# Expert weight loading and splitting moved into the first tiles of the main pipeline, and expert indices read in batches on the tensor engine

A Trainium2 kernel in raw Bass, reviewed for correctness before it was run.

## The reference

~~~python
import numpy as np
import jax
import jax.numpy as jnp
def _softmax(x, axis=-1):
    return jax.nn.softmax(x, axis=axis)
def _gelu(x):
    return jax.nn.gelu(x, approximate=True)
def _silu(x):
    return jax.nn.silu(x)
def _sigmoid(x):
    return jax.nn.sigmoid(x)
def _layernorm(x, axis=-1, eps=1e-05):
    m = jnp.mean(x, axis=axis, keepdims=True)
    v = jnp.var(x, axis=axis, keepdims=True)
    return (x - m) / jnp.sqrt(v + eps)
def _scatter_add(tgt, idx, src, axis=0):
    return tgt.at[idx].add(src)
def _segment_sum(src, seg, n):
    return jax.ops.segment_sum(src, seg, n)
kernel_name = 'mk_xattn_ffn_d1_seqx_r4_3cdfb0'
def setup_inputs(seed: int=0):
    np.random.seed(seed)
    _w = jnp.asarray
    def _rec_inputs():
        import jax
        import jax.numpy as jnp
        _rk = jax.random.key(seed)
        x = 7.22e-05 + 1 * jax.random.normal(jax.random.fold_in(_rk, 1), (128, 128, 256), jnp.float32)
        _lenS = 128 - jax.random.randint(jax.random.fold_in(_rk, 7), (128,), 0, max(1, 128 // 4) + 1, jnp.int32)
        _lenS2 = 128 - jax.random.randint(jax.random.fold_in(_rk, 8), (128,), 0, max(1, 128 // 4) + 1, jnp.int32)
        _ctx_1024P = jax.random.normal(jax.random.fold_in(_rk, 11), (128, 16, 256), jnp.float32)
        _ctx_1024c = jax.random.dirichlet(jax.random.fold_in(_rk, 511), 0.3 * jnp.ones((16,), jnp.float32), (128, 128))
        _ctx_1024t = jnp.einsum('bsk,bkd->bsd', _ctx_1024c, _ctx_1024P)
        _ctx_1024t = _ctx_1024t * jax.lax.rsqrt(jnp.mean(jnp.square(_ctx_1024t)) + 1e-12) * 0.953939
        ctx_1024 = 4.13588e-05 + 0.999923 * (_ctx_1024t + 0.3 * jax.random.normal(jax.random.fold_in(_rk, 611), (128, 128, 256), jnp.float32))
        return (x, ctx_1024)
    x, ctx_1024 = _rec_inputs()
    def _L0_xattn_setup():
        import jax, jax.numpy as jnp
        import numpy as np
        H = 16
        def _forward(queries, keys, values, Wq, bq, Wk, bk, Wv, bv, Wo, bo):
            N, L, _ = queries.shape
            q = (queries @ Wq + bq).reshape(N, L, H, -1)
            k = (keys @ Wk + bk).reshape(N, L, H, -1)
            v = (values @ Wv + bv).reshape(N, L, H, -1)
            qp = jax.nn.elu(q) + 1.0
            kp = jax.nn.elu(k) + 1.0
            D = qp.shape[-1]
            K = v.shape[-1]
            def step(sums, inp):
                q_t, k_t, v_t = inp
                sums = sums + jnp.einsum('bhd,bhk->bhdk', k_t, v_t)
                out_t = jnp.einsum('bhdk,bhd->bhk', sums, q_t)
                return (sums, out_t)
            init = jnp.zeros((N, H, D, K), qp.dtype)
            xs = (jnp.swapaxes(qp, 0, 1), jnp.swapaxes(kp, 0, 1), jnp.swapaxes(v, 0, 1))
            _, res = jax.lax.scan(step, init, xs)
            res = jnp.swapaxes(res, 0, 1)
            Z = jnp.cumsum(qp, axis=1)
            out = (res / Z).reshape(N, L, -1)
            return out @ Wo + bo
        key = jax.random.key(seed)
        ks = jax.random.split(key, 8)
        N, L, dm = (4, 512, 256)
        scale = 0.02
        rn = lambda k, shape: jax.random.normal(k, shape, dtype=jnp.float32)
        return {'queries': rn(ks[0], (N, L, dm)), 'keys': rn(ks[1], (N, L, dm)), 'values': rn(ks[2], (N, L, dm)), 'Wq': rn(ks[3], (dm, dm)) * scale, 'bq': jnp.zeros((dm,), jnp.float32), 'Wk': rn(ks[4], (dm, dm)) * scale, 'bk': jnp.zeros((dm,), jnp.float32), 'Wv': rn(ks[5], (dm, dm)) * scale, 'bv': jnp.zeros((dm,), jnp.float32), 'Wo': rn(ks[6], (dm, dm)) * scale, 'bo': jnp.zeros((dm,), jnp.float32)}
    _L0_xattn_all = _L0_xattn_setup()
    _L0_xattn_in = {k: v for k, v in _L0_xattn_all.items() if k in ('Wq', 'bq', 'Wk', 'bk', 'Wv', 'bv', 'Wo', 'bo')}
    del _L0_xattn_all
    def _L0_ffn_setup():
        import jax, jax.numpy as jnp
        import numpy as np
        B, S, H, E = (8, 1024, 256, 8)
        TEMPERATURE = 1.0
        key = jax.random.key(seed)
        ks = jax.random.split(key, 7)
        s_h = 1.0 / np.sqrt(H).astype(np.float32)
        s_h2 = 1.0 / np.sqrt(H // 2).astype(np.float32)
        return {'hidden_states': jax.random.normal(ks[0], (B, S, H), jnp.float32), 'W1': jax.random.normal(ks[1], (H, H // 2), jnp.float32) * s_h, 'b1': jnp.zeros((H // 2,), jnp.float32), 'W2': jax.random.normal(ks[2], (H // 2, E), jnp.float32) * s_h2, 'b2': jnp.zeros((E,), jnp.float32), 'expert_W': jax.random.normal(ks[3], (E, H, H), jnp.float32) * s_h, 'expert_b': jax.random.normal(ks[4], (E, H), jnp.float32)}
    _L0_ffn_all = _L0_ffn_setup()
    _L0_ffn_in = {k: v for k, v in _L0_ffn_all.items() if k in ('W1', 'b1', 'W2', 'b2', 'expert_W', 'expert_b')}
    del _L0_ffn_all
    return {'x': x, 'ctx_1024': ctx_1024, 'L0_xattn_Wq': _L0_xattn_in['Wq'], 'L0_xattn_bq': _L0_xattn_in['bq'], 'L0_xattn_Wk': _L0_xattn_in['Wk'], 'L0_xattn_bk': _L0_xattn_in['bk'], 'L0_xattn_Wv': _L0_xattn_in['Wv'], 'L0_xattn_bv': _L0_xattn_in['bv'], 'L0_xattn_Wo': _L0_xattn_in['Wo'], 'L0_xattn_bo': _L0_xattn_in['bo'], 'L0_ffn_W1': _L0_ffn_in['W1'], 'L0_ffn_b1': _L0_ffn_in['b1'], 'L0_ffn_W2': _L0_ffn_in['W2'], 'L0_ffn_b2': _L0_ffn_in['b2'], 'L0_ffn_expert_W': _L0_ffn_in['expert_W'], 'L0_ffn_expert_b': _L0_ffn_in['expert_b']}
def reference(x, ctx_1024, L0_xattn_Wq, L0_xattn_bq, L0_xattn_Wk, L0_xattn_bk, L0_xattn_Wv, L0_xattn_bv, L0_xattn_Wo, L0_xattn_bo, L0_ffn_W1, L0_ffn_b1, L0_ffn_W2, L0_ffn_b2, L0_ffn_expert_W, L0_ffn_expert_b):
    import jax
    import jax.numpy as jnp
    def _L0_xattn_ref(queries, keys, values, Wq, bq, Wk, bk, Wv, bv, Wo, bo):
        import jax, jax.numpy as jnp
        import numpy as np
        H = 16
        def _forward(queries, keys, values, Wq, bq, Wk, bk, Wv, bv, Wo, bo):
            N, L, _ = queries.shape
            q = (queries @ Wq + bq).reshape(N, L, H, -1)
            k = (keys @ Wk + bk).reshape(N, L, H, -1)
            v = (values @ Wv + bv).reshape(N, L, H, -1)
            qp = jax.nn.elu(q) + 1.0
            kp = jax.nn.elu(k) + 1.0
            D = qp.shape[-1]
            K = v.shape[-1]
            def step(sums, inp):
                q_t, k_t, v_t = inp
                sums = sums + jnp.einsum('bhd,bhk->bhdk', k_t, v_t)
                out_t = jnp.einsum('bhdk,bhd->bhk', sums, q_t)
                return (sums, out_t)
            init = jnp.zeros((N, H, D, K), qp.dtype)
            xs = (jnp.swapaxes(qp, 0, 1), jnp.swapaxes(kp, 0, 1), jnp.swapaxes(v, 0, 1))
            _, res = jax.lax.scan(step, init, xs)
            res = jnp.swapaxes(res, 0, 1)
            Z = jnp.cumsum(qp, axis=1)
            out = (res / Z).reshape(N, L, -1)
            return out @ Wo + bo
        return _forward(queries, keys, values, Wq, bq, Wk, bk, Wv, bv, Wo, bo)
    def _L0_ffn_ref(hidden_states, W1, b1, W2, b2, expert_W, expert_b):
        import jax, jax.numpy as jnp
        import numpy as np
        B, S, H, E = (8, 1024, 256, 8)
        TEMPERATURE = 1.0
        h = jax.nn.relu(jnp.einsum('bsh,hf->bsf', hidden_states, W1) + b1)
        logits = jnp.einsum('bsf,fe->bse', h, W2) + b2
        probs = jax.nn.softmax(logits / TEMPERATURE, axis=-1)
        sel = jnp.argmax(probs, axis=-1)
        out = jnp.zeros_like(hidden_states)
        for e in range(E):
            mask = (sel == e)[..., None].astype(hidden_states.dtype)
            xe = hidden_states * mask
            ye = jnp.einsum('bsh,hd->bsd', xe, expert_W[e]) + expert_b[e]
            out = out + ye * mask
        return out
    x = x + _L0_xattn_ref(_layernorm(x, axis=-1), ctx_1024, ctx_1024, L0_xattn_Wq, L0_xattn_bq, L0_xattn_Wk, L0_xattn_bk, L0_xattn_Wv, L0_xattn_bv, L0_xattn_Wo, L0_xattn_bo)
    x = x + _L0_ffn_ref(_layernorm(x, axis=-1), L0_ffn_W1, L0_ffn_b1, L0_ffn_W2, L0_ffn_b2, L0_ffn_expert_W, L0_ffn_expert_b)
    return x
_drawn_inputs = setup_inputs
def setup_inputs(seed=0):
    import zlib
    import numpy as np
    out = dict(_drawn_inputs(seed))
    spreads = {'L0_xattn_bq': (0.0, 0.1),
     'L0_xattn_bk': (0.0, 0.1),
     'L0_xattn_bv': (0.0, 0.1),
     'L0_xattn_bo': (0.0, 0.1),
     'L0_ffn_b1': (0.0, 0.1),
     'L0_ffn_b2': (0.0, 0.1)}
    factors = {}
    for name, (base, spread) in spreads.items():
        noise = np.random.default_rng([zlib.crc32(name.encode()), seed]).standard_normal(out[name].shape)
        drawn = base * np.exp(spread * noise) if base else spread * noise
        out[name] = jnp.asarray(drawn.astype(out[name].dtype))
    for name, factor in factors.items():
        out[name] = (out[name] * factor).astype(out[name].dtype)
    return out
~~~

## The kernel before

This version passed the check below.

Parts that the change does not touch are left out, as marked.

~~~python
import concourse.bass as bass
from concourse import mybir
from contextlib import ExitStack
F32 = mybir.dt.float32
F32R = mybir.dt.float32r
BF16 = mybir.dt.bfloat16
U32 = mybir.dt.uint32
I32 = mybir.dt.int32
ALU = mybir.AluOpType
ACT = mybir.ActivationFunctionType
def build(nc, x, ctx, wq, bq, wk, bk, wv, bv, wo, bo, w1, b1, w2, b2, we, be, out):
    TILES, P, D = x.shape
    KC = D // P
    E = we.shape[0]
    FF = w1.shape[1]
    C = 32
    NCH = P // C
    PAIRS = D // C
    HD = C // 2
    EPS = 1e-5
    TOKENS = TILES * P
    CAP = TOKENS + P
    SPARE = E * CAP
    ROW = D + 4
    MEAN, RSTD, TOKEN = D, D + 2, D + 3
    NOBODY = 1 << 20
    SLOTS = TILES + E
    STAGES = 5
    RING = 8
    WEIGHTS = 16 * (4 + E + 3 + 6)
    POOL_MADE = 18
    MADE = KC + 8
    FILL_STEPS = E + 4 + 3 * (E - 1) + 4
    with ExitStack() as stack:
        def sb(name, shape, dt=F32):
            return stack.enter_context(nc.sbuf_tensor(name, shape, dt))
        def bank(name):
            return stack.enter_context(nc.psum_tensor(name, [P, 512], F32))
        def sem(name):
            return stack.enter_context(nc.semaphore(name))
        buckets = nc.dram_tensor("buckets", (SPARE + P, ROW), F32, kind="Internal").ap()
        ident = sb("ident", [P, P])
        tri = sb("tri", [P, P])
        before = sb("before", [P, P], BF16)
        ones = sb("ones", [P, P], BF16)
        chunk_mask = sb("chunk_mask", [P, 2 * PAIRS, C])
        head_sel = sb("head_sel", [P, 2])
# ... lines 48 to 50 left out
        tokens = sb("tokens", [P, TILES], U32)
        pad_row = sb("pad_row", [P, ROW])
        pad_at = sb("pad_at", [P, E])
        multiples = sb("multiples", [1, TILES])
        slot_no = sb("slot_no", [1, SLOTS])
        zero_u = sb("zero_u", [P, 1], U32)
        bias_qkv = sb("bias_qkv", [P, 3 * D])
        bias_o = sb("bias_o", [P, D])
        bias_1 = sb("bias_1", [FF, 1])
        bias_2 = sb("bias_2", [P, E])
        stage_w = sb("stage_w", [P, KC, E, D])
        wqkv_hi = sb("wqkv_hi", [P, KC, 3 * D], F32R)
        wqkv_lo = sb("wqkv_lo", [P, KC, 3 * D], F32R)
        wo_hi = sb("wo_hi", [P, KC, D], F32R)
        wo_lo = sb("wo_lo", [P, KC, D], F32R)
        we_hi = sb("we_hi", [P, KC, E, D], F32R)
        we_lo = sb("we_lo", [P, KC, E, D], F32R)
        be_hi = sb("be_hi", [1, E, D], F32R)
        be_lo = sb("be_lo", [1, E, D], F32R)
        stage_be = sb("stage_be", [1, E, D])
        ones_row = sb("ones_row", [1, P], F32R)
        stage_small = sb("stage_small", [P, KC, 4 * D])
        w1_sb = sb("w1_sb", [P, KC, FF])
        w2_sb = sb("w2_sb", [FF, E])
        x_in = sb("x_in", [P, 2, D])
# ... lines 76 to 124 left out
        jump = sb("jump", [1, E])
        step_row = sb("step_row", [1, SLOTS])
        slot_e = sb("slot_e", [1, SLOTS])
        slot_row = sb("slot_row", [1, SLOTS])
        slot_used = sb("slot_used", [1, SLOTS])
        expert_of = sb("expert_of", [1, SLOTS], I32)
        row_of = sb("row_of", [1, SLOTS], I32)
        rows2 = sb("rows2", [P, RING, ROW])
        x3n = sb("x3n", [P, 2, D])
        x3_hi = sb("x3_hi", [P, 2, D], F32R)
        x3_lo = sb("x3_lo", [P, 2, D], F32R)
        sums = sb("sums", [P, RING, D])
        token = sb("token", [P, RING], U32)
        b_xc = bank("b_xc")
        b_qk = bank("b_qk")
        b_v = bank("b_v")
        b_sc = bank("b_sc")
        b_st = bank("b_st")
        b_y = bank("b_y")
        b_z = bank("b_z")
        b_o = bank("b_o")
        s_wld = sem("s_wld")
        s_cst = sem("s_cst")
        s_hi = sem("s_hi")
        s_const = sem("s_const")
        s_x = [sem("s_x0"), sem("s_x1")]
        s_ctx = [sem("s_ctx0"), sem("s_ctx1")]
        s_bucket = [sem("s_bucket0"), sem("s_bucket1")]
        s_pad = sem("s_pad")
        s_spare = sem("s_spare")
        s_st1 = sem("s_st1")
        s_mv1 = sem("s_mv1")
        s_ve1 = sem("s_ve1")
        s_rstd1 = sem("s_rstd1")
        s_xn = sem("s_xn")
        s_xb = sem("s_xb")
        s_t1 = sem("s_t1")
        s_xch = sem("s_xch")
# ... lines 163 to 208 left out
        s_fill = sem("s_fill")
        s_rows2 = [sem(f"s_rows2_{r}") for r in range(RING)]
        s_outs = [sem(f"s_outs{r}") for r in range(RING)]
        s_x3n = sem("s_x3n")
        s_x3T = sem("s_x3T")
# ... lines 214 to 225 left out
        def slot(t):
            return t[1] % 2
        def schedule(eng, step):
            def one(i, u, live):
                step(*((i, u - k) if live(k) else None for k in range(STAGES)))
            lead = STAGES + STAGES % 2
            for j in range(lead):
                one(j // 2, j % 2, lambda k: j - k >= 0)
            with eng.Fori(lead // 2, TILES // 2, 1) as i:
                for u in range(2):
                    one(i, u, lambda k: True)
            for j in range(TILES, TILES + STAGES - 1):
                one(j // 2, j % 2, lambda k: j - k < TILES)
        def tile_no(t):
            return 2 * t[0] + t[1] if isinstance(t[0], int) else TILES
        def of(dram, t):
            return dram.rearrange("(i u) p n -> i u p n", u=2)[bass.ds(half(t), 1), slot(t), :, :]\
                .rearrange("o p n -> (o p) n")
        def m(t, per=1, k=0):
            i, d = t
            return RING * per * i + per * d + k
        def turn(t):
            i, d = t
            return i + d // RING
        def slot_schedule(eng, step):
            for j in range(RING):
                step(*((0, j - k) if j - k >= 0 else None for k in range(3)))
            with eng.Fori(1, SLOTS // RING, 1) as i:
                for u in range(RING):
                    step(*((i, u - k) for k in range(3)))
            for j in range(SLOTS, SLOTS + 2):
                step(*((j // RING, j % RING - k) if j - k < SLOTS else None for k in range(3)))
        def slot_no_of(t):
            return RING * t[0] + t[1] if isinstance(t[0], int) else SLOTS
        @block.sync
        def _(sp):
            for k, w in enumerate((wq, wk, wv, wo)):
                sp.dma_start(stage_small[:, :, k * D:(k + 1) * D],
                             w.rearrange("(k p) n -> p k n", p=P)).then_inc(s_wld, 16)
            sp.dma_start(w1_sb[:, :, :], w1.rearrange("(k p) n -> p k n", p=P)).then_inc(s_wld, 16)
            sp.dma_start(w2_sb[:, :], w2).then_inc(s_wld, 16)
            for k, b in enumerate((bq, bk, bv)):
                sp.dma_start(bias_qkv[:, k * D:(k + 1) * D],
                             b.rearrange("(o n) -> o n", o=1).to_broadcast((P, D))).then_inc(s_wld, 16)
            sp.dma_start(bias_o[:, :], bo.rearrange("(o n) -> o n", o=1).to_broadcast((P, D))).then_inc(s_wld, 16)
            sp.dma_start(bias_1[:, :], b1.rearrange("(n o) -> n o", o=1)).then_inc(s_wld, 16)
            sp.dma_start(bias_2[:, :], b2.rearrange("(o n) -> o n", o=1).to_broadcast((P, E))).then_inc(s_wld, 16)
            for e in range(E):
                sp.dma_start(stage_w[:, :, e, :], we[e, :, :].rearrange("(k p) n -> p k n", p=P)).then_inc(s_wld, 16)
            sp.dma_start(stage_be[:, :, :], be.rearrange("(o e) n -> o e n", o=1)).then_inc(s_wld, 16)
            sp.wait_ge(s_const, POOL_MADE)
            sp.dma_start(buckets[SPARE:SPARE + P, :], pad_row[:, :]).then_inc(s_spare, 16)
            def step(norm, project, attend, merge, route):
                if norm:
                    if tile_no(norm) >= 2:
                        sp.wait_ge(s_xb, n(norm, k=-1))
                        sp.wait_ge(s_xn, n(norm, k=-1))
                    sp.dma_start(x_in[:, slot(norm), :], of(x, norm)).then_inc(s_x[slot(norm)], 16)
                    if tile_no(norm) >= 2:
                        sp.wait_ge(s_t1, n(norm, k=-1))
                    sp.dma_start(ctx_in[:, slot(norm), :], of(ctx, norm)).then_inc(s_ctx[slot(norm)], 16)
            schedule(sp, step)
            for s in range(2):
                sp.wait_ge(s_bucket[s], 16 * (TILES // 2))
            sp.wait_ge(s_pad, 16 * E)
            sp.wait_ge(s_spare, 16)
            sp.wait_ge(s_fill, FILL_STEPS)
            def slot_step(load, transpose, multiply):
                if load:
                    r = load[1] % RING
                    first_row = sp.value_load(row_of[0:1, bass.ds(m(load), 1)], min_val=0, max_val=SPARE)
                    if slot_no_of(load) >= RING:
                        sp.wait_ge(s_outs[r], 16 * turn(load))
                    sp.dma_start(rows2[:, r, :], buckets[bass.ds(first_row, P), :]).then_inc(s_rows2[r], 16)
            slot_schedule(sp, slot_step)
        @block.gpsimd
        def _(pool):
            pool.memset(ident[:, :], 0.0).then_inc(s_const, 1)
            pool.memset(tri[:, :], 1.0).then_inc(s_const, 1)
            pool.memset(before[:, :], 1.0).then_inc(s_const, 1)
            pool.memset(ones[:, :], 1.0).then_inc(s_const, 1)
            pool.memset(neg_half[:, :], -0.5).then_inc(s_const, 1)
            pool.memset(eps_col[:, :], EPS).then_inc(s_const, 1)
            pool.memset(onehots[:, :], 0.0).then_inc(s_const, 1)
            pool.memset(pad_row[:, :], 0.0).then_inc(s_const, 1)
            pool.memset(zero_u[:, :], 0).then_inc(s_const, 1)
            pool.iota(iota8[:, :], pattern=[[1, E]], base=0, channel_multiplier=0,
                      allow_small_or_imprecise_dtypes=True).then_inc(s_const, 1)
            pool.iota(tokens[:, :], pattern=[[P, TILES]], base=0, channel_multiplier=1).then_inc(s_const, 1)
            pool.iota(pad_at[:, :], pattern=[[CAP, E]], base=0, channel_multiplier=1,
                      allow_small_or_imprecise_dtypes=True).then_inc(s_const, 1)
            pool.iota(multiples[:, :], pattern=[[P, TILES]], base=0, channel_multiplier=0,
                      allow_small_or_imprecise_dtypes=True).then_inc(s_const, 1)
            pool.iota(slot_no[:, :], pattern=[[1, SLOTS]], base=0, channel_multiplier=0,
                      allow_small_or_imprecise_dtypes=True).then_inc(s_const, 1)
            pool.wait_ge(s_const, 14)
            pool.affine_select(out=ident[:, :], in_=ident[:, :], compare_op=ALU.not_equal, fill=1.0,
                               base=0, pattern=[[-1, P]], channel_multiplier=1).then_inc(s_const, 1)
            pool.affine_select(out=tri[:, :], in_=tri[:, :], compare_op=ALU.is_ge, fill=0.0,
                               base=0, pattern=[[1, P]], channel_multiplier=-1).then_inc(s_const, 1)
            pool.affine_select(out=before[:, :], in_=before[:, :], compare_op=ALU.is_gt, fill=0.0,
                               base=0, pattern=[[1, P]], channel_multiplier=-1).then_inc(s_const, 1)
            pool.memset(pad_row[:, TOKEN:TOKEN + 1].bitcast(U32), NOBODY).then_inc(s_const, 1)
            pool.wait_ge(s_wld, WEIGHTS)
            def step(norm, project, attend, merge, route):
                if norm:
                    pool.wait_ge(s_mv1, n(norm, k=1))
# ... lines 333 to 348 left out
                if merge:
# ... lines 350 to 355 left out
                    pool.tensor_copy(row[:, slot(merge), TOKEN:TOKEN + 1].bitcast(U32),
                                     tokens[:, bass.ds(n(merge), 1)]).then_inc(s_token, 1)
                if route:
                    pool.wait_ge(s_place, n(route, k=1))
                    pool.wait_ge(s_token, n(route, k=1))
                    pool.tensor_tensor(onehots[:, :], onehots[:, :], onehot[:, :], ALU.add).then_inc(s_hots, 1)
                    pool.indirect_dma_start(buckets, bass.IndirectOffsetOnAxis(place[:, slot(route):slot(route) + 1], 0),
                                            row[:, slot(route), :], None).then_inc(s_bucket[slot(route)], 16)
            schedule(pool, step)
            pool.wait_ge(s_count, 3)
            for e in range(E):
                pool.indirect_dma_start(buckets, bass.IndirectOffsetOnAxis(pad_place[:, e:e + 1], 0),
                                        pad_row[:, :], None).then_inc(s_pad, 16)
            def slot_step(load, transpose, multiply):
                if multiply:
                    pool.wait_ge(s_sums, m(multiply, k=1))
                    pool.wait_ge(s_tok2, m(multiply, k=1))
                if load:
                    r = load[1] % RING
                    pool.wait_ge(s_rows2[r], 16 * turn(load) + 16)
                    pool.tensor_tensor(token[:, r:r + 1], rows2[:, r, TOKEN:TOKEN + 1].bitcast(U32), zero_u[:, :],
                                       ALU.add).then_inc(s_tok2, 1)
                if multiply:
                    r = multiply[1] % RING
                    pool.indirect_dma_start(out.rearrange("t p n -> (t p) n"),
                                            bass.IndirectOffsetOnAxis(token[:, r:r + 1], 0), sums[:, r, :], None,
                                            bounds_check=TOKENS - 1, oob_is_err=False).then_inc(s_outs[r], 16)
            slot_schedule(pool, slot_step)
            for r in range(RING):
                pool.wait_ge(s_outs[r], 16 * (SLOTS // RING))
        @block.scalar
        def _(act):
            act.preload_act_table_set("natural_log_exp_and_others")
            act.wait_ge(s_wld, WEIGHTS)
            act.activation(wqkv_hi[:, :, :], stage_small[:, :, 0:3 * D], ACT.Copy).then_inc(s_hi, 1)
            act.activation(wo_hi[:, :, :], stage_small[:, :, 3 * D:4 * D], ACT.Copy).then_inc(s_hi, 1)
            act.activation(be_hi[:, :, :], stage_be[:, :, :], ACT.Copy).then_inc(s_hi, 1)
            for k in range(KC):
                act.activation(we_hi[:, k, :, :], stage_w[:, k, :, :], ACT.Copy).then_inc(s_hi, 1)
            act.wait_ge(s_const, POOL_MADE)
            act.activation(ones_row[:, :], tri[0:1, :], ACT.Copy).then_inc(s_hi, 1)
            act.wait_ge(s_cst, MADE)
            def step(norm, project, attend, merge, route):
                if attend:
                    if tile_no(attend) >= 1:
                        act.wait_ge(s_rz, n(attend))
                    act.wait_ge(s_z, n(attend, k=1))
                    act.activation(z[:, :], b_z[:, 0:D], ACT.Copy).then_inc(s_zc, 1)
                    act.activation(z_ln[:, :], b_z[:, 0:D], ACT.Ln).then_inc(s_zc, 1)
                    act.wait_ge(s_zc, n(attend, 2, 2))
                    act.activation(z_inv[:, :], z_ln[:, :], ACT.Exp, scale=-1.0).then_inc(s_zinv, 1)
                if project:
                    act.wait_ge(s_qkb, n(project, k=1))
                    act.activation(qk_exp[:, :], qk[:, :], ACT.Exp).then_inc(s_exp, 1)
                if route:
                    act.wait_ge(s_x2T, n(route, k=1))
                    act.activation(x2_f[:, :], b_z[:, 0:D], ACT.Copy).then_inc(s_x2f, 1)
                if attend:
                    act.wait_ge(s_states, n(attend, k=1))
                    act.activation(state[C:2 * C, :, :], b_st[C:2 * C, 0:D].rearrange("p (a b) -> p a b", b=C),
                                   ACT.Copy).then_inc(s_state, 1)
                    act.activation(state[2 * C:P, :, :], b_st[2 * C:P, 0:D].rearrange("p (a b) -> p a b", b=C),
                                   ACT.Copy).then_inc(s_state, 1)
                if project:
                    act.activation(qk_pos[:, :], qk[:, :], ACT.Relu).then_inc(s_exp, 1)
                if route:
                    act.wait_ge(s_hid, n(route, k=1))
                    act.activation(hT[:, :], b_y[0:FF, 0:P], ACT.Relu, bias=bias_1[:, :]).then_inc(s_hT, 1)
                if norm:
                    act.wait_ge(s_t1, n(norm, k=1))
                    act.activation(xc_hi[:, :], b_xc[:, :], ACT.Copy).then_inc(s_xch, 1)
                if merge:
                    act.wait_ge(s_attT, n(merge, k=1))
                    act.activation(attT_hi[:, :], b_sc[:, 0:D], ACT.Copy).then_inc(s_ath, 1)
                if project:
                    act.wait_ge(s_qkT, n(project, k=1))
                    for h in range(2):
                        act.activation(qsel[:, slot(project), :, h, :], qkT[:, 0, :, :], ACT.Copy,
                                       scale=head_sel[:, h:h + 1]).then_inc(s_qsel, 1)
                if attend:
                    act.wait_ge(s_o, n(attend, k=1))
                    act.activation(res0[:, :, :],
                                   b_o[:, :].rearrange("p (a h b) -> p a h b", h=2, b=C)[:, :, 0, :],
                                   ACT.Copy, scale=head_sel[:, 0:1]).then_inc(s_res0, 1)
            schedule(act, step)
            def slot_step(load, transpose, multiply):
                if transpose:
                    act.wait_ge(s_x3T, m(transpose, k=1))
                    act.activation(x3_hi[:, transpose[1] % 2, :], (b_xc, b_sc)[transpose[1] % 2][:, 0:D],
                                   ACT.Copy).then_inc(s_x3h, 1)
            slot_schedule(act, slot_step)
        @block.vector
        def _(dve):
            dve.memset(head_sel[:, 0:1], 0.0).then_inc(s_cst, 1)
            dve.memset(head_sel[:, 1:2], 1.0).then_inc(s_cst, 1)
            dve.memset(one_e[:, :], 1.0).then_inc(s_cst, 1)
            dve.wait_ge(s_cst, 3)
            for c in range(NCH):
                dve.memset(head_sel[C * c:C * c + HD, 0:1], 1.0)
                last = dve.memset(head_sel[C * c:C * c + HD, 1:2], 0.0)
            last.then_inc(s_cst, 1)
            dve.wait_ge(s_const, POOL_MADE)
            for c in range(NCH):
                for h in range(2 * PAIRS):
                    last = dve.tensor_copy(chunk_mask[C * c:C * c + C, h, :], tri[C * c:C * c + C, C * c:C * c + C])
            last.then_inc(s_cst, 1)
            dve.wait_ge(s_hi, KC + 4)
            dve.tensor_tensor(wqkv_lo[:, :, :], stage_small[:, :, 0:3 * D], wqkv_hi[:, :, :].bitcast(F32),
                              ALU.subtract).then_inc(s_cst, 1)
            dve.tensor_tensor(wo_lo[:, :, :], stage_small[:, :, 3 * D:4 * D], wo_hi[:, :, :].bitcast(F32),
                              ALU.subtract).then_inc(s_cst, 1)
            dve.tensor_tensor(be_lo[:, :, :], stage_be[:, :, :], be_hi[:, :, :].bitcast(F32), ALU.subtract).then_inc(s_cst, 1)
            for k in range(KC):
                dve.tensor_tensor(we_lo[:, k, :, :], stage_w[:, k, :, :], we_hi[:, k, :, :].bitcast(F32),
                                  ALU.subtract).then_inc(s_cst, 1)
            dve.wait_ge(s_cst, MADE)
            def step(norm, project, attend, merge, route):
                if norm:
                    dve.wait_ge(s_x[slot(norm)], 16 * half(norm) + 16)
                    dve.bn_stats(st1[:, :], x_in[:, slot(norm), :]).then_inc(s_st1, 1)
                    dve.wait_ge(s_st1, n(norm, k=1))
                if route:
                    dve.wait_ge(s_rstd2, n(route, k=1))
                    dve.tensor_scalar(x2n[:, :], row[:, slot(route), 0:D], row[:, slot(route), MEAN:MEAN + 1],
                                      row[:, slot(route), RSTD:RSTD + 1], ALU.subtract, ALU.mult).then_inc(s_x2n, 1)
                if norm:
                    dve.bn_aggr(mv1[:, :], st1[:, :]).then_inc(s_mv1, 1)
                if project:
                    dve.wait_ge(s_qk, n(project, k=1))
                    dve.tensor_tensor(qk[:, :], b_qk[:, :], bias_qkv[:, 0:2 * D], ALU.add).then_inc(s_qkb, 1)
# ... lines 486 to 489 left out
                if norm:
                    dve.wait_ge(s_rstd1, n(norm, k=1))
                    if tile_no(norm) >= 1:
                        dve.wait_ge(s_t1, n(norm))
                    dve.tensor_scalar(xn[:, :], x_in[:, slot(norm), :], mv1[:, 0:1], rstd1[:, 0:1],
                                      ALU.subtract, ALU.mult).then_inc(s_xn, 1)
                if attend:
                    dve.wait_ge(s_sc, n(attend, k=1))
# ... lines 498 to 506 left out
                if merge:
                    dve.wait_ge(s_ath, n(merge, k=1))
                    dve.tensor_tensor(attT_lo[:, :], b_sc[:, 0:D], attT_hi[:, :].bitcast(F32), ALU.subtract).then_inc(s_atl, 1)
                if route:
                    dve.max(top[:, :], logits[:, :]).then_inc(s_pick, 1)
                    dve.wait_ge(s_pick, n(route, 3, 2))
                if project:
                    dve.wait_ge(s_qkp, n(project, k=1))
                    dve.transpose(qkT[:, :, :, :].rearrange("p q a b -> p (q a b)"), qkp[:, :]).then_inc(s_qkT, 1)
                if route:
                    dve.max_index(pick[:, :], top[:, :], logits[:, :]).then_inc(s_pick, 1)
                if norm:
                    dve.wait_ge(s_xch, n(norm, k=1))
                    dve.tensor_tensor(xc_lo[:, :], b_xc[:, :], xc_hi[:, :].bitcast(F32), ALU.subtract).then_inc(s_xcl, 1)
                if route:
                    if tile_no(route) >= 1:
                        dve.wait_ge(s_hots, n(route))
                    dve.wait_ge(s_pick, n(route, 3, 3))
                    dve.tensor_scalar(onehot[:, :], iota8[:, :], pick[:, 0:1], None, ALU.is_equal).then_inc(s_hot, 1)
                if merge:
                    dve.wait_ge(s_y, n(merge, k=1))
                    dve.wait_ge(s_xb, n(merge, k=1))
                    if tile_no(merge) >= 2:
                        dve.wait_ge(s_bucket[slot(merge)], 16 * half(merge))
                    dve.tensor_tensor(row[:, slot(merge), 0:D], b_y[:, 0:D], xb[:, slot(merge), :], ALU.add).then_inc(s_x1s, 1)
                    dve.wait_ge(s_x1s, n(merge, k=1))
                    dve.bn_stats(st2[:, :], row[:, slot(merge), 0:D]).then_inc(s_st2, 1)
                    dve.wait_ge(s_st2, n(merge, k=1))
                if attend:
                    dve.wait_ge(s_res0, n(attend, k=1))
                    dve.scalar_tensor_tensor(resT[:, :, :],
                                             b_o[:, :].rearrange("p (a h b) -> p a h b", h=2, b=C)[:, :, 1, :],
                                             head_sel[:, 1:2], res0[:, :, :], ALU.mult, ALU.add).then_inc(s_resT, 1)
                if merge:
                    dve.bn_aggr(row[:, slot(merge), MEAN:MEAN + 2], st2[:, :]).then_inc(s_mv2, 1)
                if attend:
                    dve.wait_ge(s_zprod, n(attend, k=1))
                    dve.scalar_tensor_tensor(rz[:, :], z_prod[:, :], 2.0, z_inv[:, :], ALU.subtract, ALU.mult,
                                             reverse0=True).then_inc(s_rz, 1)
                    dve.wait_ge(s_resT, n(attend, k=1))
                    dve.transpose(res[:, :], resT[:, :, :].rearrange("p a b -> p (a b)")).then_inc(s_res, 1)
                if route:
# ... lines 549 to 552 left out
                    dve.tensor_scalar(place[:, slot(route):slot(route) + 1], pick[:, 0:1], float(CAP), rank[:, 0:1],
                                      ALU.mult, ALU.add).then_inc(s_place, 1)
            schedule(dve, step)
            done = [0]
            def chain(ins):
# ... lines 558 to 564 left out
            for e in range(E):
                chain(dve.tensor_scalar(over[:, :], multiples[:, :], count[0:1, e:e + 1], None, ALU.is_lt, ALU.add,
                                        accum_out=fill[:, e:e + 1]))
            chain(dve.tensor_tensor_scan(fill_sum[:, :], one_e[:, :], fill[:, :], 0.0, ALU.mult, ALU.add))
            chain(dve.tensor_scalar(jump[:, :], fill[:, :], float(-P), float(CAP), ALU.mult, ALU.add))
            chain(dve.tensor_scalar(slot_row[:, :], slot_no[:, :], float(P), None, ALU.mult))
            chain(dve.memset(slot_e[:, :], 0.0))
            for e in range(E - 1):
# ... lines 573 to 582 left out
            assert done[0] == FILL_STEPS
            def slot_step(load, transpose, multiply):
                if transpose:
                    dve.wait_ge(s_x3h, m(transpose, k=1))
                    dve.tensor_tensor(x3_lo[:, transpose[1] % 2, :], (b_xc, b_sc)[transpose[1] % 2][:, 0:D],
                                      x3_hi[:, transpose[1] % 2, :].bitcast(F32), ALU.subtract).then_inc(s_x3l, 1)
                if load:
                    r = load[1] % RING
# ... lines 591 to 593 left out
                    dve.tensor_scalar(x3n[:, load[1] % 2, :], rows2[:, r, 0:D], rows2[:, r, MEAN:MEAN + 1],
                                      rows2[:, r, RSTD:RSTD + 1], ALU.subtract, ALU.mult).then_inc(s_x3n, 1)
                if multiply:
                    r = multiply[1] % RING
                    dve.wait_ge(s_prod, m(multiply, k=1))
                    if slot_no_of(multiply) >= RING:
                        dve.wait_ge(s_outs[r], 16 * turn(multiply))
                    dve.tensor_tensor(sums[:, r, :], (b_qk, b_v)[multiply[1] % 2][:, 0:D], rows2[:, r, 0:D],
                                      ALU.add).then_inc(s_sums, 1)
            slot_schedule(dve, slot_step)
        @block.tensor
        def _(pe):
            pe.wait_ge(s_const, POOL_MADE)
            pe.wait_ge(s_cst, MADE)
            pe.wait_ge(s_wld, WEIGHTS)
            def split_product(dst, lhs_hi, lhs_lo, rhs_hi, rhs_lo, last_of_group=True):
                parts = [(k, a, b) for k in range(KC) for a, b in
# ... lines 611 to 614 left out
            def rows(c):
                return slice(C * c, C * c + C)
            def step(norm, project, attend, merge, route):
                a = slot(attend) if attend else 0
                def score(pairs):
# ... lines 620 to 624 left out
                def attention(pairs):
# ... lines 626 to 632 left out
                    return last
                def project_to(dst, of_ctx, first):
                    at = D * of_ctx
                    return split_product(dst, lambda k: xc_hi[:, at + k * P:at + (k + 1) * P],
# ... lines 637 to 675 left out
                if route:
                    pe.wait_ge(s_x2f, n(route, k=1))
                    for k in range(KC):
                        last = pe.matmul(b_y[0:FF, 0:P], w1_sb[:, k, :], x2_f[:, k * P:(k + 1) * P],
                                         start=(k == 0), stop=(k == KC - 1))
                    last.then_inc(s_hid, 1)
                if norm:
                    pe.wait_ge(s_xn, n(norm, k=1))
                    pe.wait_ge(s_ctx[slot(norm)], 16 * half(norm) + 16)
                    for k in range(KC):
                        pe.transpose(b_xc[:, k * P:(k + 1) * P], xn[:, k * P:(k + 1) * P], ident[:, :])
                    for k in range(KC):
                        last = pe.transpose(b_xc[:, D + k * P:D + (k + 1) * P],
                                            ctx_in[:, slot(norm), k * P:(k + 1) * P], ident[:, :])
                    last.then_inc(s_t1, 1)
                if attend:
                    pe.wait_ge(s_state, n(attend, 2, 2))
                    if tile_no(attend) >= 1:
                        pe.wait_ge(s_resT, n(attend))
                    pe.wait_ge(s_scores, n(attend, k=1))
                if merge:
                    pe.wait_ge(s_att, n(merge, k=1))
                    for k in range(KC):
                        last = pe.transpose(b_sc[:, k * P:(k + 1) * P], att[:, k * P:(k + 1) * P], ident[:, :])
                    last.then_inc(s_attT, 1)
# ... lines 701 to 705 left out
                if merge:
                    pe.wait_ge(s_atl, n(merge, k=1))
                    split_product(b_y[:, 0:D],
                                  lambda k: attT_hi[:, k * P:(k + 1) * P], lambda k: attT_lo[:, k * P:(k + 1) * P],
                                  lambda k: wo_hi[:, k, :], lambda k: wo_lo[:, k, :]).then_inc(s_y, 1)
                if attend:
                    attention(range(PAIRS // 2, PAIRS)).then_inc(s_o, 1)
                if route:
                    pe.wait_ge(s_hot, n(route, k=1))
                    if project:
                        pe.wait_ge(s_vb, n(project, k=1))
                    if tile_no(route) >= 1:
                        pe.wait_ge(s_hots, n(route))
                    pe.matmul(b_v[:, D:D + E], before[:, :], onehot[:, :], start=True, stop=False)
                    pe.matmul(b_v[:, D:D + E], ones[:, :], onehots[:, :], start=False, stop=True).then_inc(s_ranked, 1)
            schedule(pe, step)
            pe.wait_ge(s_hots, TILES)
            pe.wait_ge(s_rank, TILES)
            pe.matmul(b_v[:, 0:E], ones[:, :], onehots[:, :], start=True, stop=True).then_inc(s_count, 1)
            pe.wait_ge(s_fill, FILL_STEPS)
            def slot_step(load, transpose, multiply):
                if transpose:
                    h = transpose[1] % 2
                    pe.wait_ge(s_x3n, m(transpose, k=1))
                    if slot_no_of(transpose) >= 2:
                        pe.wait_ge(s_x3l, m(transpose, k=-1))
                    for k in range(KC):
                        last = pe.transpose((b_xc, b_sc)[h][:, k * P:(k + 1) * P], x3n[:, h, k * P:(k + 1) * P], ident[:, :])
                    last.then_inc(s_x3T, 1)
                if multiply:
                    h = multiply[1] % 2
                    e = pe.value_load(expert_of[0:1, bass.ds(m(multiply), 1)], min_val=0, max_val=E - 1)
                    pe.wait_ge(s_x3l, m(multiply, k=1))
                    if slot_no_of(multiply) >= 2:
                        pe.wait_ge(s_sums, m(multiply, k=-1))
                    dst = (b_qk, b_v)[h][:, 0:D]
                    split_product(dst,
                                  lambda k: x3_hi[:, h, k * P:(k + 1) * P], lambda k: x3_lo[:, h, k * P:(k + 1) * P],
                                  lambda k: we_hi[:, k, bass.ds(e, 1), :], lambda k: we_lo[:, k, bass.ds(e, 1), :],
                                  last_of_group=False)
                    pe.matmul(dst, ones_row[:, :], be_hi[0:1, bass.ds(e, 1), :], start=False, stop=False)
                    pe.matmul(dst, ones_row[:, :], be_lo[0:1, bass.ds(e, 1), :], start=False, stop=True)\
                        .then_inc(s_prod, 1)
            slot_schedule(pe, slot_step)
_INS = ["x", "ctx_1024", "L0_xattn_Wq", "L0_xattn_bq", "L0_xattn_Wk", "L0_xattn_bk", "L0_xattn_Wv",
        "L0_xattn_bv", "L0_xattn_Wo", "L0_xattn_bo", "L0_ffn_W1", "L0_ffn_b1", "L0_ffn_W2", "L0_ffn_b2",
        "L0_ffn_expert_W", "L0_ffn_expert_b"]
def kernel(**inputs):
    import numpy as np
    import concourse.bacc as bacc
    from concourse.bass_utils import run_bass_kernel_spmd
    nc = bacc.Bacc("TRN2", target_bir_lowering=False, num_devices=1)
    arrays, args = {}, []
    for name in _INS:
        a = np.ascontiguousarray(inputs[name])
        arrays[f"in_{name}"] = a
        args.append(nc.dram_tensor(f"in_{name}", a.shape, mybir.dt.from_np(a.dtype), kind="ExternalInput").ap())
    out = nc.dram_tensor("out", arrays["in_x"].shape, F32, kind="ExternalOutput").ap()
    build(nc, *args, out)
    return run_bass_kernel_spmd(nc, [arrays], core_ids=[0]).results[0]["out"]
~~~

## The change

The expert weights and biases are needed only in the last phase, so their loads leave the prologue and are issued after the second tile's x and ctx loads, on a semaphore of their own. The scalar and vector engines make the high and low float32r parts during early pipeline tiles, and the tensor engine waits for the result before the slot phase. In the slot phase the tensor engine reads the expert numbers of a whole trip at its head instead of one before each product. The first tile can thus start sooner, and register loads no longer sit between matmuls.

~~~diff
--- before.py
+++ after.py
@@ -26,11 +26,12 @@
     NOBODY = 1 << 20
     SLOTS = TILES + E
     STAGES = 5
     RING = 8
-    WEIGHTS = 16 * (4 + E + 3 + 6)
+    WEIGHTS = 16 * 12
+    EXPERTS = 16 * (E + 1)
     POOL_MADE = 18
-    MADE = KC + 8
+    MADE = 7
     FILL_STEPS = E + 4 + 3 * (E - 1) + 4
     with ExitStack() as stack:
         def sb(name, shape, dt=F32):
             return stack.enter_context(nc.sbuf_tensor(name, shape, dt))
@@ -143,8 +144,11 @@
         b_y = bank("b_y")
         b_z = bank("b_z")
         b_o = bank("b_o")
         s_wld = sem("s_wld")
+        s_eld = sem("s_eld")
+        s_ehi = sem("s_ehi")
+        s_elo = sem("s_elo")
         s_cst = sem("s_cst")
         s_hi = sem("s_hi")
         s_const = sem("s_const")
         s_x = [sem("s_x0"), sem("s_x1")]
@@ -246,14 +250,17 @@
             return RING * per * i + per * d + k
         def turn(t):
             i, d = t
             return i + d // RING
-        def slot_schedule(eng, step):
+        def slot_schedule(eng, step, begin=lambda first, how_many: None):
+            begin((0, 0), RING - 2)
             for j in range(RING):
                 step(*((0, j - k) if j - k >= 0 else None for k in range(3)))
             with eng.Fori(1, SLOTS // RING, 1) as i:
+                begin((i, -2), RING)
                 for u in range(RING):
                     step(*((i, u - k) for k in range(3)))
+            begin((SLOTS // RING, -2), 2)
             for j in range(SLOTS, SLOTS + 2):
                 step(*((j // RING, j % RING - k) if j - k < SLOTS else None for k in range(3)))
         def slot_no_of(t):
             return RING * t[0] + t[1] if isinstance(t[0], int) else SLOTS
@@ -269,13 +276,14 @@
                              b.rearrange("(o n) -> o n", o=1).to_broadcast((P, D))).then_inc(s_wld, 16)
             sp.dma_start(bias_o[:, :], bo.rearrange("(o n) -> o n", o=1).to_broadcast((P, D))).then_inc(s_wld, 16)
             sp.dma_start(bias_1[:, :], b1.rearrange("(n o) -> n o", o=1)).then_inc(s_wld, 16)
             sp.dma_start(bias_2[:, :], b2.rearrange("(o n) -> o n", o=1).to_broadcast((P, E))).then_inc(s_wld, 16)
-            for e in range(E):
-                sp.dma_start(stage_w[:, :, e, :], we[e, :, :].rearrange("(k p) n -> p k n", p=P)).then_inc(s_wld, 16)
-            sp.dma_start(stage_be[:, :, :], be.rearrange("(o e) n -> o e n", o=1)).then_inc(s_wld, 16)
-            sp.wait_ge(s_const, POOL_MADE)
-            sp.dma_start(buckets[SPARE:SPARE + P, :], pad_row[:, :]).then_inc(s_spare, 16)
+            def load_experts():
+                for e in range(E):
+                    sp.dma_start(stage_w[:, :, e, :], we[e, :, :].rearrange("(k p) n -> p k n", p=P)).then_inc(s_eld, 16)
+                sp.dma_start(stage_be[:, :, :], be.rearrange("(o e) n -> o e n", o=1)).then_inc(s_eld, 16)
+                sp.wait_ge(s_const, POOL_MADE)
+                sp.dma_start(buckets[SPARE:SPARE + P, :], pad_row[:, :]).then_inc(s_spare, 16)
             def step(norm, project, attend, merge, route):
                 if norm:
                     if tile_no(norm) >= 2:
                         sp.wait_ge(s_xb, n(norm, k=-1))
@@ -283,8 +291,10 @@
                     sp.dma_start(x_in[:, slot(norm), :], of(x, norm)).then_inc(s_x[slot(norm)], 16)
                     if tile_no(norm) >= 2:
                         sp.wait_ge(s_t1, n(norm, k=-1))
                     sp.dma_start(ctx_in[:, slot(norm), :], of(ctx, norm)).then_inc(s_ctx[slot(norm)], 16)
+                    if tile_no(norm) == 1:
+                        load_experts()
             schedule(sp, step)
             for s in range(2):
                 sp.wait_ge(s_bucket[s], 16 * (TILES // 2))
             sp.wait_ge(s_pad, 16 * E)
@@ -388,11 +398,8 @@
             act.preload_act_table_set("natural_log_exp_and_others")
             act.wait_ge(s_wld, WEIGHTS)
             act.activation(wqkv_hi[:, :, :], stage_small[:, :, 0:3 * D], ACT.Copy).then_inc(s_hi, 1)
             act.activation(wo_hi[:, :, :], stage_small[:, :, 3 * D:4 * D], ACT.Copy).then_inc(s_hi, 1)
-            act.activation(be_hi[:, :, :], stage_be[:, :, :], ACT.Copy).then_inc(s_hi, 1)
-            for k in range(KC):
-                act.activation(we_hi[:, k, :, :], stage_w[:, k, :, :], ACT.Copy).then_inc(s_hi, 1)
             act.wait_ge(s_const, POOL_MADE)
             act.activation(ones_row[:, :], tri[0:1, :], ACT.Copy).then_inc(s_hi, 1)
             act.wait_ge(s_cst, MADE)
             def step(norm, project, attend, merge, route):
@@ -423,8 +430,14 @@
                     act.activation(hT[:, :], b_y[0:FF, 0:P], ACT.Relu, bias=bias_1[:, :]).then_inc(s_hT, 1)
                 if norm:
                     act.wait_ge(s_t1, n(norm, k=1))
                     act.activation(xc_hi[:, :], b_xc[:, :], ACT.Copy).then_inc(s_xch, 1)
+                if norm and tile_no(norm) == 2:
+                    act.wait_ge(s_eld, EXPERTS)
+                    act.activation(be_hi[:, :, :], stage_be[:, :, :], ACT.Copy).then_inc(s_ehi, 1)
+                if norm and 2 <= tile_no(norm) < 2 + KC:
+                    piece = tile_no(norm) - 2
+                    act.activation(we_hi[:, piece, :, :], stage_w[:, piece, :, :], ACT.Copy).then_inc(s_ehi, 1)
                 if merge:
                     act.wait_ge(s_attT, n(merge, k=1))
                     act.activation(attT_hi[:, :], b_sc[:, 0:D], ACT.Copy).then_inc(s_ath, 1)
                 if project:
@@ -458,17 +471,13 @@
             for c in range(NCH):
                 for h in range(2 * PAIRS):
                     last = dve.tensor_copy(chunk_mask[C * c:C * c + C, h, :], tri[C * c:C * c + C, C * c:C * c + C])
             last.then_inc(s_cst, 1)
-            dve.wait_ge(s_hi, KC + 4)
+            dve.wait_ge(s_hi, 3)
             dve.tensor_tensor(wqkv_lo[:, :, :], stage_small[:, :, 0:3 * D], wqkv_hi[:, :, :].bitcast(F32),
                               ALU.subtract).then_inc(s_cst, 1)
             dve.tensor_tensor(wo_lo[:, :, :], stage_small[:, :, 3 * D:4 * D], wo_hi[:, :, :].bitcast(F32),
                               ALU.subtract).then_inc(s_cst, 1)
-            dve.tensor_tensor(be_lo[:, :, :], stage_be[:, :, :], be_hi[:, :, :].bitcast(F32), ALU.subtract).then_inc(s_cst, 1)
-            for k in range(KC):
-                dve.tensor_tensor(we_lo[:, k, :, :], stage_w[:, k, :, :], we_hi[:, k, :, :].bitcast(F32),
-                                  ALU.subtract).then_inc(s_cst, 1)
             dve.wait_ge(s_cst, MADE)
             def step(norm, project, attend, merge, route):
                 if norm:
                     dve.wait_ge(s_x[slot(norm)], 16 * half(norm) + 16)
@@ -522,8 +531,17 @@
                     if tile_no(route) >= 1:
                         dve.wait_ge(s_hots, n(route))
                     dve.wait_ge(s_pick, n(route, 3, 3))
                     dve.tensor_scalar(onehot[:, :], iota8[:, :], pick[:, 0:1], None, ALU.is_equal).then_inc(s_hot, 1)
+                if norm and tile_no(norm) == 3:
+                    dve.wait_ge(s_ehi, 1)
+                    dve.tensor_tensor(be_lo[:, :, :], stage_be[:, :, :], be_hi[:, :, :].bitcast(F32),
+                                      ALU.subtract).then_inc(s_elo, 1)
+                if norm and 3 <= tile_no(norm) < 3 + KC:
+                    piece = tile_no(norm) - 3
+                    dve.wait_ge(s_ehi, 2 + piece)
+                    dve.tensor_tensor(we_lo[:, piece, :, :], stage_w[:, piece, :, :], we_hi[:, piece, :, :].bitcast(F32),
+                                      ALU.subtract).then_inc(s_elo, 1)
                 if merge:
                     dve.wait_ge(s_y, n(merge, k=1))
                     dve.wait_ge(s_xb, n(merge, k=1))
                     if tile_no(merge) >= 2:
@@ -722,8 +740,13 @@
             pe.wait_ge(s_hots, TILES)
             pe.wait_ge(s_rank, TILES)
             pe.matmul(b_v[:, 0:E], ones[:, :], onehots[:, :], start=True, stop=True).then_inc(s_count, 1)
             pe.wait_ge(s_fill, FILL_STEPS)
+            pe.wait_ge(s_elo, 1 + KC)
+            experts = []
+            def load_experts(first, how_many):
+                for k in range(how_many):
+                    experts.append(pe.value_load(expert_of[0:1, bass.ds(m(first, k=k), 1)], min_val=0, max_val=E - 1))
             def slot_step(load, transpose, multiply):
                 if transpose:
                     h = transpose[1] % 2
                     pe.wait_ge(s_x3n, m(transpose, k=1))
@@ -733,9 +756,9 @@
                         last = pe.transpose((b_xc, b_sc)[h][:, k * P:(k + 1) * P], x3n[:, h, k * P:(k + 1) * P], ident[:, :])
                     last.then_inc(s_x3T, 1)
                 if multiply:
                     h = multiply[1] % 2
-                    e = pe.value_load(expert_of[0:1, bass.ds(m(multiply), 1)], min_val=0, max_val=E - 1)
+                    e = experts.pop(0)
                     pe.wait_ge(s_x3l, m(multiply, k=1))
                     if slot_no_of(multiply) >= 2:
                         pe.wait_ge(s_sums, m(multiply, k=-1))
                     dst = (b_qk, b_v)[h][:, 0:D]
@@ -745,9 +768,9 @@
                                   last_of_group=False)
                     pe.matmul(dst, ones_row[:, :], be_hi[0:1, bass.ds(e, 1), :], start=False, stop=False)
                     pe.matmul(dst, ones_row[:, :], be_lo[0:1, bass.ds(e, 1), :], start=False, stop=True)\
                         .then_inc(s_prod, 1)
-            slot_schedule(pe, slot_step)
+            slot_schedule(pe, slot_step, load_experts)
 _INS = ["x", "ctx_1024", "L0_xattn_Wq", "L0_xattn_bq", "L0_xattn_Wk", "L0_xattn_bk", "L0_xattn_Wv",
         "L0_xattn_bv", "L0_xattn_Wo", "L0_xattn_bo", "L0_ffn_W1", "L0_ffn_b1", "L0_ffn_W2", "L0_ffn_b2",
         "L0_ffn_expert_W", "L0_ffn_expert_b"]
 def kernel(**inputs):
~~~

## The check

The check is the build for the chip, then a run in the instruction-level simulator with its race detector on. The run must end, and the outputs must be finite and agree with the reference within bounds. The ways it can end:

A. it passes
B. a data race: two accesses to the same memory (SBUF, PSUM or DRAM) that nothing orders, a PSUM bank conflict among them
C. a semaphore race: a wait that different increments can meet, or an increment or clear that is not ordered with a wait and can change what the wait sees
D. deadlock or hang: instructions wait on each other for ever, whether the build finds the cycle, the simulator stops, or the run times out
E. NaN or inf turns up in an output or on the way
F. wrong values: finite, but they differ from the reference by more than the check allows
G. a read of memory that was never written or still holds another tile's data, or an access out of bounds
H. the build refuses the kernel: no space, an operand or instruction that the hardware rules do not allow, or a check of the builder such as low-precision accumulation
I. the chip stops the program with an error

## The review, before the run

**Prologue counts.** The loads left on `s_wld` are four matrices, `w1`, `w2`, three qkv biases, `bo`, `b1` and `b2`. That is 12, which matches `WEIGHTS = 16 * 12`. On `s_cst` there are three memsets, the last `head_sel` memset, the last mask copy, `wqkv_lo` and `wo_lo`: 7, matching `MADE = 7`. `s_hi` gets `wqkv_hi`, `wo_hi` and `ones_row`: 3, matching `dve.wait_ge(s_hi, 3)`. Everything PE, Pool and ACT read early lies within those 12 loads.

**Expert loads.** Eight `we` DMAs and one `be` DMA increment `s_eld`, and `EXPERTS = 16 * (E + 1)` is the full 144. No wait takes a partial count, so the completion order of DMAs sharing the semaphore does not matter. `tile_no` yields `TILES` inside `Fori`, so `tile_no(norm) == 1` holds only in the unrolled lead of six steps, once. The tail has no `norm`. The same holds for ACT (tiles 2 and 3) and DVE (tiles 3 and 4), all below 6.

**Order of the split.** ACT waits for `s_eld`, then writes `be_hi`, `we_hi[0]`, `we_hi[1]`, taking `s_ehi` to 1, 2, 3. DVE waits for 1 before `be_lo` and for `2 + piece` before each `we_lo`. These increments come from one engine in order. DVE's reads of `stage_w` and `stage_be` are ordered after the DMAs through ACT's wait. DVE raises `s_elo` three times, and PE has `pe.wait_ge(s_elo, 1 + KC)` before any slot product. That also orders PE after ACT's writes. `stage_w` and `stage_be` are loaded once, so no reuse hazard exists.

**Deadlock.** In step 1 SP waits for `s_const` 18, which Pool reaches without needing anything from SP. Pool waits for `s_wld` only afterwards, and those loads were issued earlier. In step 2 the wait added to ACT is only for those DMAs. DVE in step 3 needs ACT's step 2, and DVE in step 4 needs ACT's step 3. ACT's step 3 needs PE and DVE work no later than step 3, so there is no cycle.

**Spare rows.** The write of `pad_row` to `buckets[SPARE:...]` still follows the `s_const` wait, and SP still waits for `s_spare` before the slot loads. Pool's scatters land at `e * CAP + rank`. Padding reaches at most `e * CAP + TOKENS + 127`, below the next bucket. Issuing the spare write later therefore makes no new overlap.

**Expert indices.** In the lead, `begin((0, 0), RING - 2)` reads slots 0–5, and steps 2–7 multiply those six. In the loop, `begin((i, -2), RING)` reads `8i-2 .. 8i+5`, and the multiplies `(i, u-2)` for u = 0..7 use the same eight in that order. With i = 1..16 this covers 6–133. The tail reads 17·8−2 = 134 and 135, and both are multiplied at j = 136 and 137. Each `pop(0)` takes a value loaded in the same region, so no loop value crosses the back edge or goes stale. All reads of `expert_of` come after PE's `s_fill` wait, and nothing writes it later. Other engines get the no-op `begin`.

**Layouts and numerics.** The same slices, dtypes and float32r subtraction are used, only later. PSUM use and its waits in the slot phase are unchanged. Three more semaphores are needed. The visible declarations and the small gaps suggest about a hundred in all, against 256 on the core, of which some are reserved.

**Least trusted place.** The eight expert registers now live together on PE in one loop body, beside the loop counter, the wait values and the operand addresses. Before, each lived for one step. The number of `value_load` calls is still 6 + 8 + 2 = 16, and SP emits a comparable number for `row_of`. Eight live values should fit, but the allocator's limit is not visible. The next doubt is the omitted code, which could hold a wait on a changed count. Names such as `MADE` would follow the change.

Chances: A 0.87, B 0.03, C 0.01, D 0.02, E 0.01, F 0.01, G 0.01, H 0.03, I 0.01.

Forecast: A

## The result

The version passed the check.

## Which parts matter

Each of these was run through the same check:

- the change without its part at lines 273 to 394 (from `for e in range(E):`) of the kernel before: failed with a semaphore race ("SemaphoreRace: Activation (I-841) waits for semaphore $100 s_wld >= 192, which can be met by SP (I-52) (incremented it to 16), SP (I-53) (incremented it to 32), SP (I-54) (incremented it to 48), SP (I-55) (incremented it to 64), SP (I-56) (incremented it to 80), SP (I-57) (incremented it to 96), SP (I-58) (incremented it to 112), SP (I-59) (incremented it to 128), SP (I-60) (incremented it to 144), SP (I-61) (incremented it to 160), SP (I-62) (incremented it to 176), SP (I-63) (incremented it to 192) and also by SP (I-58) (incremented it to 112), SP (I-5")
- the change without its part at lines 427 to 462 (from `if merge:`) of the kernel before: deadlocked ("DeadlockException: Deadlock detected! / simulate(): machine quiescent with 18 timeline(s) still parked — deadlock: /   core 0 I-1203: parked on SemWait { wait: SyncWait { sync_type: semaphore, id: 105, ant_name: Some("s_hi"), wait_mode: sem_ge_imm, wait_value: Some(6), wait_reg: None }, receive_overhead_ns: 7 }")
- the change without its part at lines 467 to 526 (from `dve.tensor_tensor(be_lo[:, :, :], stage_be[:, :, :], be_hi[:, :, :].bi`) of the kernel before: failed with a data race ("RaceCondition: Single-core race (core 0) / WRITE(stage_be) without proper synchronization with prior op READ(stage_be) which is DVE instruction #78, but this WRITE is only synchronized with DVE instructions through #0. The current op is SDMA packets on HWDGE queue of SP (qSPDynamicHW) engines 0 (#24 on engine 0). / Prior Instruction I-1209 : DVE TensorTensor out=[dt.float32r@be_lo_set:[[2048, 1], [1, 2048]]] in=[dt.float32@stage_be_set:[[2048, 1], [1, 2048]], dt.float32@be_hi_set:[[2048, 1], [1, 2048]]] op=AluOpType.subtract  update:S[s_cst]++1")

## Why

The change moves one producer chain from the prologue into early pipeline steps. Four edits have to agree: where the loads are issued, which semaphore they raise, where ACT and DVE make the parts, and what each wait expects. The three runs with a part left out show that the edits depend on each other.

**Loads.** Twelve DMAs remain on `s_wld`, and `WEIGHTS = 16 * 12` is their full sum, 192. The nine expert DMAs raise `s_eld`, and `EXPERTS = 16 * (E + 1)` is their full sum, 144. The waits on each ask for everything on that semaphore, so the order in which its DMAs finish cannot matter.

With the loads left in the prologue on `s_wld`, and ACT's `be_hi` and `we_hi` copies left there too, 21 DMAs raise it to 336 while the waits ask for 192. That run failed with "waits for semaphore $100 s_wld >= 192, which can be met by" one set of increments "and also by" another. A wait for 192 on a shared semaphore does not tell the first twelve loads from the expert loads; the second semaphore removes that ambiguity.

**Prologue counts.** ACT now raises `s_hi` three times, and DVE has `dve.wait_ge(s_hi, 3)`. The run that kept the old wait and lacked ACT's pieces in the steps parked on `s_hi` with `wait_value: Some(6)`. That is `KC + 4` with KC = 2, and only three increments exist. `MADE = 7` likewise equals the seven `s_cst` increments counted in the review.

**Reads of `stage_be` and `stage_w`.** SP issues the DMAs at `tile_no(norm) == 1`. ACT waits `act.wait_ge(s_eld, EXPERTS)` at tile 2 and then writes the high parts. DVE waits `s_ehi` at 1 and `2 + piece` before each low part. DVE has no wait on `s_eld`; its reads of the staging buffers are ordered through ACT. The passing run shows no race report on these reads.

With the low parts left in DVE's prologue, the detector reported "WRITE(stage_be) without proper synchronization with prior op READ(stage_be)". The reader was a subtract that updates `s_cst`. Nothing ordered that read with the SP load, which came after it in that run.

**Static tests.** `tile_no` returns `TILES` for a loop variable, so these branches appear only in the six unrolled lead steps. SP acts at tile 1, ACT at 2 and 3, DVE at 3 and 4. Each is emitted once, giving `s_ehi` 3 and `s_elo` 3. A piece placed at tile 6 or later would never be emitted, and PE's `pe.wait_ge(s_elo, 1 + KC)` would not be met (not run).

**Expert registers.** `begin` reads slots 0–5, then `8i-2` to `8i+5` for i = 1 to 16, then 134 and 135. The pops take them in that order, in the same region of code. Reading eight in the lead instead of six would leave two lead values for the loop's first pops on every trip, which would select wrong experts (not run).

**Not settled.** No run leaves out the register batching or PE's wait on `s_elo`, so only the pass and the counting support them. PE also waits on `s_fill`, raised by DVE much later in its code, and whether that alone would satisfy the detector is not shown. Whether the new order is faster is not shown either.

## On a chip

The pass does not show that the kernel is faster on a chip: the Trainium skill's page on DMA says that all issued transfers share the same 16 engines and interleave, so the expert loads can still compete with the early tiles' `x` and `ctx` loads. How closely the chip's float32r high and low parts match the simulated ones is shown by nothing here.

## The review in hindsight

The forecast was right. The deciding step was counting each semaphore against its waits and noting that "No wait takes a partial count". The three ablations fail on points the review checked: the `s_wld` total, the `s_hi` total, and the order of DVE's reads against the DMAs. The review also traced that DVE's reads are "ordered after the DMAs through ACT's wait".

Two steps were thinner than they read. "ACT's step 3 needs PE and DVE work no later than step 3, so there is no cycle" was asserted without walking the waits, and part of that code is left out above; the pass confirms only that the run does not deadlock. The semaphore budget was compared as "about a hundred in all, against 256". The tool messages give `s_wld` number 100 and `s_hi` 105, which matches numbering in declaration order from 100, so the room may be smaller than the review allowed. The build accepted it, and the review had no line that showed the starting number.

## What to carry to other kernels

When loads move out of a prologue but stay in flight beside it, give them their own semaphore and make every wait ask for the full sum. A wait for 192 on a semaphore that other loads still raise was reported here as a semaphore race. Move the consumers together with the loads and recount every prologue wait: a leftover reader became a data race, and a leftover count of 6 against 3 increments became a deadlock.
